# Modulated deformable 3x3 convolution with batch norm and ReLU

A Trainium2 kernel in raw Bass, and a series of changes to it. Each change is traced through the code, then its result is given.

Each of 48 blocks covers eight image rows. Stage A convolves a block for its offsets and mask, transposes its rows through the PSUM tensor `xt` into a corner table in DRAM, and computes gather indices and bilinear weights. Stage B has GPSIMD gather corner rows into a three-slot ring, ScalarE and VectorE blend them, and TensorE transpose the blend and multiply it by the weights into `acc`, after which ScalarE applies batch norm and ReLU. Stage A of the first image runs ahead, and afterwards stage A of block b+12 is woven into stage B of block b. Hand-placed semaphores with cumulative counts order all engines and DMAs.

## The inputs

The reference program's inputs, by name, type and shape:

~~~text
x: float32 [4, 256, 96, 96]
L0_conv_w_off: float32 [27, 256, 3, 3]
L0_conv_b_off: float32 [27]
L0_conv_w: float32 [256, 256, 3, 3]
L0_conv_gamma: float32 [256]
L0_conv_beta: float32 [256]
L0_conv_mean: float32 [256]
L0_conv_var: float32 [256]
~~~

## The kernel

This version passes the check below.

~~~python
import numpy as np
import concourse.bass as bass
from concourse import mybir
from contextlib import ExitStack
N, C, O, H, W = 4, 256, 256, 96, 96
TAPS = 9
EPS = 1e-5
P = 128
HALVES = C // P
ROWS = 8
PIX = ROWS * W
VISITS = ROWS // 2
TILES = PIX // P
TRI = 3
GROUPS = TILES // TRI
GPIX = TRI * P
GROWS = GPIX // W
BPI = H // ROWS
BLOCKS = N * BPI
TRIPLES = GROUPS * TAPS
TW = W + 2
TH = H + 1
NOFF = 3 * TAPS
RING = 3
CORNERS = 4
IDX = TILES * TAPS
WTS = IDX * CORNERS
DXP = 32
def shape_constants():
    ident = np.eye(P, dtype=np.float32)
    sel = np.zeros((3 * DXP, NOFF), np.float32)
    for dx in range(3):
        sel[dx * DXP + np.arange(NOFF), np.arange(NOFF)] = 1.0
    tap = np.arange(TAPS)
    kxy = np.broadcast_to(np.concatenate([tap % 3 - 1, tap // 3 - 1]), (P, 2 * TAPS)).astype(np.float32)
    lane, blk, tile = np.meshgrid(np.arange(P), np.arange(BLOCKS), np.arange(TILES), indexing="ij")
    pix = tile * P + lane
    gxy = np.stack([pix % W, (blk % BPI) * ROWS + pix // W], -1).astype(np.float32)
    return {"ident": ident, "sel": sel, "kxy": np.ascontiguousarray(kxy),
            "gxy": np.ascontiguousarray(gxy.reshape(P, BLOCKS * TILES * 2))}
def build(nc, x, w_off, b_off, w, gamma, beta, mean, var, ident_in, sel_in, kxy_in, gxy_in, out):
    f32, i32, u32 = mybir.dt.float32, mybir.dt.int32, mybir.dt.uint32
    ALU = mybir.AluOpType
    ACT = mybir.ActivationFunctionType
    ds = bass.ds
    tables = [nc.dram_tensor(f"corner_table{n}", (TH * TW, 2 * C), f32, kind="Internal").ap() for n in range(N)]
    ctx = ExitStack()
    with ctx:
        def sb(name, shape, dt=f32):
            return ctx.enter_context(nc.sbuf_tensor(name, shape, dt))
        def pb(name, shape):
            return ctx.enter_context(nc.psum_tensor(name, shape, f32))
        def sem(name):
            return ctx.enter_context(nc.semaphore(name))
        ident = sb("ident", [P, P])
        sel = sb("sel", [3 * DXP, NOFF])
        kxy = sb("kxy", [P, 2 * TAPS])
        gxy = sb("gxy", [P, BLOCKS * TILES * 2])
        zeros = sb("zeros", [P, 2 * C])
        w_cko = sb("w_cko", [P, HALVES * TAPS, O])
        woff_c = sb("woff_c", [P, HALVES * 3, 3 * DXP])
        boff = sb("boff", [P, NOFF])
        bn = sb("bn", [P, 4, HALVES])
        bn_t = sb("bn_t", [P, 4, HALVES])
        bn_scale = sb("bn_scale", [P, HALVES])
        bn_bias = sb("bn_bias", [P, HALVES])
        xbuf = [sb(f"xbuf{i}", [P, HALVES, (ROWS + 2) * W]) for i in range(2)]
        trow = [sb(f"trow{i}", [W, ROWS, C]) for i in range(2)]
        zc = sb("zc", [3 * DXP, GROWS, W])
        om = sb("om", [P, TILES, NOFF])
        mask = sb("mask", [P, TILES, TAPS])
        pos = sb("pos", [P, TILES, 2, TAPS])
        pos_i = sb("pos_i", [P, TILES, 2, TAPS], i32)
        base = sb("base", [P, TILES, 2, TAPS])
        above = sb("above", [P, TILES, 2, TAPS])
        frac1 = sb("frac1", [P, TILES, 2, TAPS])
        frac0 = sb("frac0", [P, TILES, 2, TAPS])
        my = sb("my", [P, 2, TILES, TAPS])
        idx_all = sb("idx_all", [P, BLOCKS * IDX], u32)
        wts_all = sb("wts_all", [P, BLOCKS * WTS])
        idx_cur = [sb(f"idx_cur{i}", [P, IDX], u32) for i in range(2)]
        wts_cur = [sb(f"wts_cur{i}", [P, WTS]) for i in range(2)]
        corners = sb("corners", [P, RING, TRI, CORNERS * C])
        val = [sb(f"val{i}", [P, TRI, C]) for i in range(2)]
        val_c = [sb(f"val_c{i}", [P, HALVES, GPIX]) for i in range(2)]
        out_sb = [sb(f"out_sb{i}", [P, HALVES, GPIX]) for i in range(2)]
        acc = [pb(f"acc{i}", [P, 512]) for i in range(HALVES)]
        vt = [pb(f"vt{i}", [P, HALVES, 512]) for i in range(2)]
        zo = pb("zo", [P, 512])
        xt = pb("xt", [P, 2, C])
        flat_ring = corners[:, :, :, :].rearrange("p r t c -> p (r t c)")
        w_raw = flat_ring[:, 0:HALVES * C * TAPS].rearrange("p (h c k) -> p h c k", h=HALVES, k=TAPS)
        woff_raw = flat_ring[0:NOFF, HALVES * C * TAPS:(HALVES + 1) * C * TAPS].rearrange("p (c k) -> p c k", k=TAPS)
        loaded = sem("loaded")
        filled = sem("filled")
        padded = sem("padded")
        woff_done = sem("woff_done")
        w_turned = sem("w_turned")
        w_copied = sem("w_copied")
        bn_root = sem("bn_root")
        setup_step = sem("setup_step")
        setup_done = sem("setup_done")
        x_loaded = [sem(f"x_loaded{i}") for i in range(2)]
        xt_ready = sem("xt_ready")
        xt_free = sem("xt_free")
        rows_free = sem("rows_free")
        table_written = sem("table_written")
        z_ready = sem("z_ready")
        z_free = sem("z_free")
        zc_ready = sem("zc_ready")
        om_ready = sem("om_ready")
        om_full = sem("om_full")
        mask_ready = sem("mask_ready")
        math_step = sem("math_step")
        cur_ready = sem("cur_ready")
        gathered = [sem(f"gathered{i}") for i in range(RING)]
        turns = sem("turns")
        product = sem("product")
        mixed = sem("mixed")
        transposed = sem("transposed")
        evicted = sem("evicted")
        multiplied = sem("multiplied")
        acc_free = sem("acc_free")
        out_free = sem("out_free")
        stored = [sem(f"stored{i}") for i in range(GROUPS)]
        N_LOADS = 12
        LOADED = 16 * N_LOADS
        MIX = 3 * TRI
        W_BANKS = HALVES * TAPS // 2
        block = ctx.enter_context(nc.Block())
        x_v = x.rearrange("n (h c) r w -> n c h (r w)", c=P)
        out_v = out.rearrange("n (h o) r w -> n o h (r w)", o=P)
        table_v = [t.rearrange("(y x) (d c) -> x y d c", x=TW, d=2) for t in tables]
        @block.sync
        def _(sp):
            def load_rows(img, i):
                buf, done = xbuf[i % 2], x_loaded[i % 2]
                src = x_v[ds(img, 1)].rearrange("n c h r -> (n c) h r")
                r0 = i * ROWS * W
                zero_row = zeros[:, 0:HALVES * W].rearrange("p (h w) -> p h w", h=HALVES)
                top = src[:, :, r0 - W:r0] if i > 0 else zero_row
                bottom = src[:, :, r0 + PIX:r0 + PIX + W] if i < BPI - 1 else zero_row
                sp.dma_start(buf[:, :, 0:W], top).then_inc(done, 16)
                sp.dma_start(buf[:, :, W:W + PIX], src[:, :, r0:r0 + PIX]).then_inc(done, 16)
                sp.dma_start(buf[:, :, W + PIX:], bottom).then_inc(done, 16)
            def stage_a(img, a, i, next_img):
                t = table_v[img]
                sp.wait_ge(xt_free, 1 + VISITS * (a + 1))
                if a > 0:
                    sp.wait_ge(table_written, 32 * a)
                sp.sem_inc(rows_free, 1)
                y = i * ROWS + 1
                sp.dma_start(t[1:1 + W, y:y + ROWS, 0, :], trow[i % 2][:, :, :]).then_inc(table_written, 16)
                sp.dma_start(t[1:1 + W, y - 1:y - 1 + ROWS, 1, :], trow[i % 2][:, :, :]).then_inc(table_written, 16)
                if next_img is not None:
                    sp.wait_ge(xt_ready, VISITS * (a + 1))
                    load_rows(next_img, (i + 2) % BPI)
            def store(img, b, i, h):
                g = GROUPS * b + h
                sp.wait_ge(acc_free, g + 2)
                if g > 0:
                    sp.wait_ge(stored[1 - h], 16 * ((g + 1) // 2))
                sp.sem_inc(out_free, 1)
                dst = out_v[ds(img, 1)].rearrange("n o h r -> (n o) h r")
                r0 = i * PIX + h * GPIX
                sp.dma_start(dst[:, :, r0:r0 + GPIX], out_sb[h][:, :, :]).then_inc(stored[h], 16)
            def stage_a_next(a_img, a, i):
                n = a_img if i + 2 < BPI else a_img + 1
                return n if n < N else None
            sp.sem_inc(rows_free, 1)
            sp.sem_inc(out_free, 1)
            sp.wait_ge(filled, 1)
            load_rows(0, 0)
            sp.dma_start(ident[:, :], ident_in).then_inc(loaded, 16)
            sp.dma_start(woff_raw, w_off.rearrange("o c a b -> o c (a b)")).then_inc(loaded, 16)
            load_rows(0, 1)
            sp.dma_start(sel[:, :], sel_in).then_inc(loaded, 16)
            sp.dma_start(boff[:, :], b_off.rearrange("(a n) -> a n", a=1).broadcast_to([P, NOFF])).then_inc(loaded, 16)
            sp.dma_start(kxy[:, :], kxy_in).then_inc(loaded, 16)
            sp.dma_start(gxy[:, :], gxy_in).then_inc(loaded, 16)
            for j, v in enumerate((gamma, beta, mean, var)):
                sp.dma_start(bn[:, j, :], v.rearrange("(h p) -> p h", p=P),
                             allow_slow_non_contiguous=True).then_inc(loaded, 16)
            for h in range(HALVES):
                sp.dma_start(w_raw[:, h], w[h * P:(h + 1) * P].rearrange("o c a b -> o c (a b)")).then_inc(loaded, 16)
            for n in range(N):
                t = table_v[n]
                sp.dma_start(t[1:1 + W, 0, 0, :], zeros[0:W, 0:C]).then_inc(padded, 16)
                sp.dma_start(t[1:1 + W, TH - 1, 1, :], zeros[0:W, 0:C]).then_inc(padded, 16)
                for col in (0, TW - 1):
                    sp.dma_start(t[col, :, :, :].rearrange("y d c -> y (d c)"), zeros[0:TH, :]).then_inc(padded, 16)
            for i in range(BPI):
                stage_a(0, i, i, stage_a_next(0, i, i))
            for m in range(N):
                for i in range(BPI):
                    b = m * BPI + i
                    store(m, b, i, 0)
                    if m + 1 < N:
                        stage_a(m + 1, b + BPI, i, stage_a_next(m + 1, b + BPI, i))
                    store(m, b, i, 1)
            for h in range(GROUPS):
                sp.wait_ge(stored[h], 16 * BLOCKS)
            sp.wait_ge(table_written, 32 * BLOCKS)
            sp.wait_ge(padded, 16 * 4 * N)
        @block.gpsimd
        def _(pool):
            nc.gpsimd.memset(zeros[:, :], 0.0).then_inc(filled, 1)
            nc.gpsimd.memset(woff_c[:, :, :], 0.0).then_inc(filled, 1)
            nc.gpsimd.memset(zc[:, :, :], 0.0).then_inc(filled, 1)
            pool.wait_ge(padded, 16 * 4 * N)
            pool.wait_ge(setup_done, 1)
            for m in range(N):
                with pool.Fori(0, BPI // 2) as pair:
                    for par in range(2):
                        b = pair * 2 + (m * BPI + par)
                        if m + 1 < N:
                            pool.wait_ge(table_written, (b + BPI) * 32)
                        else:
                            pool.wait_ge(table_written, BLOCKS * 32)
                        pool.wait_ge(cur_ready, b + 1)
                        for s in range(TRIPLES):
                            slot, tap, h = s % RING, s % TAPS, s // TAPS
                            for j in range(TRI):
                                col = (TRI * h + j) * TAPS + tap
                                pool.wait_ge(mixed, b * (TRIPLES * MIX) + (MIX * s + 7 + j))
                                pool.sem_inc(turns, 1)
                                nc.gpsimd.indirect_dma_start(
                                    out=corners[:, slot, j, :], out_offset=None,
                                    in_=tables[m],
                                    in_offset=bass.IndirectOffsetOnAxis(ap=idx_cur[par][:, col:col + 1], axis=0),
                                ).then_inc(gathered[slot], 16)
        @block.scalar
        def _(act):
            def copy_rows(a, par, part):
                if part == 0:
                    act.wait_ge(rows_free, a + 1)
                for v in range(part * VISITS // 2, (part + 1) * VISITS // 2):
                    act.wait_ge(xt_ready, a * VISITS + (v + 1))
                    nc.scalar.copy(trow[par][:, 2 * v:2 * v + 2, :], xt[0:W, :, :]).then_inc(xt_free, 1)
            def sigmoid(a):
                act.wait_ge(om_full, a + 1)
                nc.scalar.activation(mask[:, :, :], om[:, :, 2 * TAPS:3 * TAPS], ACT.Sigmoid).then_inc(mask_ready, 1)
            def first_product(b, par, s):
                slot, tap, h = s % RING, s % TAPS, s // TAPS
                t1 = b * TRIPLES + s + 1
                if s == 0:
                    act.wait_ge(cur_ready, b + 1)
                act.wait_ge(gathered[slot], b * (48 * TRIPLES // RING) + 48 * (s // RING + 1))
                act.wait_ge(transposed, t1)
                for j in range(TRI):
                    col = ((TRI * h + j) * TAPS + tap) * CORNERS
                    nc.scalar.activation(val[s % 2][:, j, :], corners[:, slot, j, 0:C], ACT.Copy,
                                         scale=wts_cur[par][:, col:col + 1]).then_inc(product, 1)
            def evict(b, s):
                t1 = b * TRIPLES + s + 1
                act.wait_ge(transposed, t1 + 2)
                act.wait_ge(multiplied, t1)
                nc.scalar.copy(val_c[s % 2][:, :, :], vt[s % 2][:, :, 0:GPIX]).then_inc(evicted, 1)
            def finish_group(b, h):
                act.wait_ge(multiplied, b * TRIPLES + (TAPS * (h + 1) + 2))
                act.wait_ge(out_free, b * GROUPS + (h + 1))
                nc.scalar.activation(out_sb[h][:, 0, :], acc[0][:, 0:GPIX], ACT.Relu,
                                     bias=bn_bias[:, 0:1], scale=bn_scale[:, 0:1])
                nc.scalar.activation(out_sb[h][:, 1, :], acc[1][:, 0:GPIX], ACT.Relu,
                                     bias=bn_bias[:, 1:2], scale=bn_scale[:, 1:2]).then_inc(acc_free, 1)
            def stage_b(b, par, with_a, last):
                for s in range(TRIPLES):
                    if s + 1 < TRIPLES:
                        first_product(b, par, s + 1)
                    elif not last:
                        first_product(b + 1, 1 - par, 0)
                    evict(b, s)
                    if s % TAPS == TAPS - 1:
                        finish_group(b, s // TAPS)
                    if with_a and s == 3:
                        copy_rows(b + BPI, par, 0)
                    if with_a and s == 9:
                        copy_rows(b + BPI, par, 1)
                    if with_a and s == 12:
                        sigmoid(b + BPI)
            act.sem_inc(xt_free, 1)
            act.sem_inc(evicted, 2)
            act.sem_inc(acc_free, 1)
            with act.Fori(0, BPI // 2) as pair:
                for par in range(2):
                    a = pair * 2 + par
                    copy_rows(a, par, 0)
                    copy_rows(a, par, 1)
                    sigmoid(a)
            act.wait_ge(loaded, LOADED)
            act.wait_ge(setup_step, 1)
            nc.scalar.activation(bn_t[:, 1, :], bn_t[:, 0, :], ACT.Sqrt).then_inc(bn_root, 1)
            act.wait_ge(setup_done, 1)
            first_product(0, 0, 0)
            with act.Fori(0, (BLOCKS - BPI) // 2) as pair:
                for par in range(2):
                    stage_b(pair * 2 + par, par, True, False)
            with act.Fori((BLOCKS - BPI) // 2, BLOCKS // 2 - 1) as pair:
                for par in range(2):
                    stage_b(pair * 2 + par, par, False, False)
            stage_b(BLOCKS - 2, 0, False, False)
            stage_b(BLOCKS - 1, 1, False, True)
        @block.vector
        def _(dve):
            def shift_partials(a, part):
                dve.wait_ge(z_ready, a * 2 + (part + 1))
                z = zo[0:3 * DXP, 0:GPIX].rearrange("p (r w) -> p r w", w=W)
                nc.vector.tensor_copy(zc[0:DXP, :, 1:W], z[0:DXP, :, 0:W - 1])
                nc.vector.tensor_copy(zc[DXP:2 * DXP, :, :], z[DXP:2 * DXP, :, :])
                nc.vector.tensor_copy(zc[2 * DXP:3 * DXP, :, 0:W - 1],
                                      z[2 * DXP:3 * DXP, :, 1:W]).then_inc(zc_ready, 1)
            def take_offsets(a, part):
                dve.wait_ge(om_ready, a * 2 + (part + 1))
                op = nc.vector.tensor_tensor(
                    om[:, TRI * part:TRI * (part + 1), :],
                    zo[:, GPIX:GPIX + TRI * NOFF].rearrange("p (t n) -> p t n", n=NOFF),
                    boff[:, :].unsqueeze(1).broadcast_to([P, TRI, NOFF]), ALU.add)
                op.then_inc(z_free, 1)
            MATH = 18
            def coordinates(a):
                done = [0]
                def step(ins):
                    done[0] += 1
                    ins.then_inc(math_step, 1)
                    dve.wait_ge(math_step, a * MATH + done[0])
                om_xy = om[:, :, 0:2 * TAPS]
                pos_f = pos[:, :, :, :].rearrange("p t d k -> p t (d k)")
                flat = [v[:, :, :, :].rearrange("p t d k -> p (t d k)") for v in (pos, pos_i, base, above, frac1, frac0)]
                pos1, posi1, base1, above1, frac11, frac01 = flat
                grid = gxy[:, ds(a * (TILES * 2), TILES * 2)].rearrange("p (t d) -> p t d", d=2)
                dve.wait_ge(z_free, a * 2 + 3)
                dve.sem_inc(om_full, 1)
                step(nc.vector.tensor_tensor(pos_f, om_xy, kxy[:, :].unsqueeze(1).broadcast_to([P, TILES, 2 * TAPS]), ALU.add))
                step(nc.vector.tensor_tensor(pos[:, :, :, :], pos[:, :, :, :],
                                             grid.unsqueeze(3).broadcast_to([P, TILES, 2, TAPS]), ALU.add))
                step(nc.vector.tensor_scalar(pos1, pos1, -1.0, float(H), ALU.max, ALU.min))
                step(nc.vector.tensor_copy(posi1, pos1))
                step(nc.vector.tensor_copy(base1, posi1))
                step(nc.vector.tensor_tensor(above1, base1, pos1, ALU.is_gt))
                step(nc.vector.tensor_tensor(base1, base1, above1, ALU.subtract))
                step(nc.vector.tensor_scalar(base1, base1, float(H - 1), None, ALU.min))
                step(nc.vector.tensor_tensor(frac11, pos1, base1, ALU.subtract))
                step(nc.vector.tensor_scalar(frac01, frac11, -1.0, 1.0, ALU.mult, ALU.add))
                bx, by = base[:, :, 0, :], base[:, :, 1, :]
                step(nc.vector.tensor_scalar(above[:, :, 0, :], by, float(TW), float(TW + 1), ALU.mult, ALU.add))
                idx = idx_all[:, ds(a * IDX, IDX)].rearrange("p (t k) -> p t k", k=TAPS)
                step(nc.vector.tensor_tensor(idx, above[:, :, 0, :], bx, ALU.add))
                dve.wait_ge(mask_ready, a + 1)
                step(nc.vector.tensor_tensor(my[:, 0], frac0[:, :, 1, :], mask[:, :, :], ALU.mult))
                step(nc.vector.tensor_tensor(my[:, 1], frac1[:, :, 1, :], mask[:, :, :], ALU.mult))
                wq = wts_all[:, ds(a * WTS, WTS)].rearrange("p (t k q) -> p t k q", k=TAPS, q=CORNERS)
                for q in range(CORNERS):
                    fx = (frac0, frac1)[q // 2][:, :, 0, :]
                    step(nc.vector.tensor_tensor(wq[:, :, :, q], my[:, q % 2], fx, ALU.mult))
                assert done[0] == MATH
            def take_block(b, par):
                nc.vector.tensor_copy(idx_cur[par][:, :], idx_all[:, ds(b * IDX, IDX)])
                nc.vector.tensor_copy(wts_cur[par][:, :], wts_all[:, ds(b * WTS, WTS)]).then_inc(cur_ready, 1)
            def mix(b, par, s):
                slot, tap, h = s % RING, s % TAPS, s // TAPS
                for q in range(1, CORNERS):
                    for j in range(TRI):
                        if q == 1:
                            dve.wait_ge(product, b * (TRIPLES * TRI) + (TRI * s + j + 1))
                        else:
                            dve.wait_ge(mixed, b * (TRIPLES * MIX) + (27 + MIX * s + TRI * (q - 2) + j + 1))
                        col = ((TRI * h + j) * TAPS + tap) * CORNERS + q
                        nc.vector.scalar_tensor_tensor(
                            val[s % 2][:, j, :], corners[:, slot, j, q * C:(q + 1) * C], wts_cur[par][:, col:col + 1],
                            val[s % 2][:, j, :], ALU.mult, ALU.add).then_inc(mixed, 1)
            def stage_b(b, par, with_a, last):
                for s in range(TRIPLES):
                    mix(b, par, s)
                    if with_a and s == 2:
                        shift_partials(b + BPI, 0)
                    if with_a and s == 5:
                        take_offsets(b + BPI, 0)
                    if with_a and s == 7:
                        shift_partials(b + BPI, 1)
                    if with_a and s == 10:
                        take_offsets(b + BPI, 1)
                    if with_a and s == 12:
                        coordinates(b + BPI)
                    if s == 13 and not last:
                        take_block(b + 1, 1 - par)
            dve.sem_inc(z_free, 1)
            dve.sem_inc(mixed, RING * MIX)
            dve.sem_inc(w_copied, 2)
            dve.wait_ge(filled, 3)
            dve.wait_ge(woff_done, 1)
            nc.vector.tensor_copy(
                woff_c[:, :, :].rearrange("p g (x n) -> p g x n", x=3)[:, :, :, 0:NOFF],
                vt[0][:, 0, 0:HALVES * TAPS * NOFF].rearrange("p (g x n) -> p g x n", x=3, n=NOFF)).then_inc(w_copied, 1)
            dve.wait_ge(loaded, LOADED)
            with dve.Fori(0, BPI // 2) as pair:
                for par in range(2):
                    a = pair * 2 + par
                    for part in range(2):
                        shift_partials(a, part)
                        take_offsets(a, part)
                    coordinates(a)
            take_block(0, 0)
            steps = [0]
            def step(ins):
                steps[0] += 1
                ins.then_inc(setup_step, 1)
                dve.wait_ge(setup_step, steps[0])
            step(nc.vector.tensor_scalar(bn_t[:, 0, :], bn[:, 3, :], EPS, None, ALU.add))
            for k in range(W_BANKS):
                dve.wait_ge(w_turned, k + 1)
                nc.vector.tensor_copy(w_cko[:, 2 * k:2 * k + 2, :].rearrange("p g o -> p (g o)"),
                                      vt[1][:, k % 2, :]).then_inc(w_copied, 1)
            dve.wait_ge(bn_root, 1)
            v_e, root, y, t2 = (bn_t[:, j, :] for j in range(4))
            step(nc.vector.reciprocal(y, root))
            step(nc.vector.tensor_tensor(t2, y, y, ALU.mult))
            step(nc.vector.tensor_tensor(t2, t2, v_e, ALU.mult))
            step(nc.vector.tensor_scalar(t2, t2, -0.5, 1.5, ALU.mult, ALU.add))
            step(nc.vector.tensor_tensor(y, y, t2, ALU.mult))
            step(nc.vector.tensor_tensor(bn_scale[:, :], bn[:, 0, :], y, ALU.mult))
            step(nc.vector.tensor_tensor(t2, bn[:, 2, :], bn_scale[:, :], ALU.mult))
            nc.vector.tensor_tensor(bn_bias[:, :], bn[:, 1, :], t2, ALU.subtract).then_inc(setup_done, 1)
            with dve.Fori(0, (BLOCKS - BPI) // 2) as pair:
                for par in range(2):
                    stage_b(pair * 2 + par, par, True, False)
            with dve.Fori((BLOCKS - BPI) // 2, BLOCKS // 2 - 1) as pair:
                for par in range(2):
                    stage_b(pair * 2 + par, par, False, False)
            stage_b(BLOCKS - 2, 0, False, False)
            stage_b(BLOCKS - 1, 1, False, True)
        @block.tensor
        def _(pe):
            def convolve(a, par, part):
                if part == 0:
                    pe.wait_ge(x_loaded[par], (a - par) * 24 + 48)
                pe.wait_ge(z_free, a * 2 + (part + 1))
                for g in range(HALVES * 3):
                    half, ky = g // 3, g % 3
                    r = part * GROWS + ky
                    mm = nc.tensor.matmul(zo[0:3 * DXP, 0:GPIX], woff_c[:, g, :],
                                          xbuf[par][:, half, r * W:(r + GROWS) * W],
                                          start=(g == 0), stop=(g == HALVES * 3 - 1))
                mm.then_inc(z_ready, 1)
            def turn_rows(a, par, part):
                for v in range(part * VISITS // 2, (part + 1) * VISITS // 2):
                    pe.wait_ge(xt_free, a * VISITS + (v + 1))
                    for j in range(2):
                        for half in range(HALVES):
                            r = 2 * v + j + 1
                            mm = nc.tensor.transpose(xt[0:W, j, half * P:(half + 1) * P],
                                                     xbuf[par][:, half, r * W:(r + 1) * W], ident[:, :])
                    mm.then_inc(xt_ready, 1)
            def sum_taps(a, part):
                pe.wait_ge(zc_ready, a * 2 + (part + 1))
                zc_f = zc[:, :, :].rearrange("p r w -> p (r w)")
                for j in range(TRI):
                    mm = nc.tensor.matmul(zo[:, GPIX + j * NOFF:GPIX + (j + 1) * NOFF],
                                          zc_f[:, j * P:(j + 1) * P], sel[:, :], start=True, stop=True)
                mm.then_inc(om_ready, 1)
            def transpose_values(b, s):
                t1 = b * TRIPLES + s + 1
                pe.wait_ge(evicted, t1)
                for j in range(TRI):
                    pe.wait_ge(mixed, b * (TRIPLES * MIX) + (27 + MIX * s + 7 + j))
                    for half in range(HALVES):
                        mm = nc.tensor.transpose(vt[s % 2][:, half, j * P:(j + 1) * P],
                                                 val[s % 2][:, j, half * P:(half + 1) * P], ident[:, :])
                mm.then_inc(transposed, 1)
            def multiply(b, s):
                tap, h = s % TAPS, s // TAPS
                pe.wait_ge(evicted, b * TRIPLES + s + 3)
                if tap == 0:
                    pe.wait_ge(acc_free, b * GROUPS + (h + 1))
                for oh in range(HALVES):
                    for half in range(HALVES):
                        mm = nc.tensor.matmul(acc[oh][:, 0:GPIX],
                                              w_cko[:, half * TAPS + tap, oh * P:(oh + 1) * P],
                                              val_c[s % 2][:, half, :],
                                              start=(tap == 0 and half == 0),
                                              stop=(tap == TAPS - 1 and half == HALVES - 1))
                mm.then_inc(multiplied, 1)
            def stage_b(b, par, with_a, last):
                for s in range(TRIPLES):
                    group_end = s % TAPS == TAPS - 1
                    if group_end:
                        multiply(b, s)
                    if s + 1 < TRIPLES:
                        transpose_values(b, s + 1)
                    elif not last:
                        transpose_values(b + 1, 0)
                    if not group_end:
                        multiply(b, s)
                    if with_a and s == 0:
                        convolve(b + BPI, par, 0)
                    if with_a and s == 2:
                        turn_rows(b + BPI, par, 0)
                    if with_a and s == 3:
                        sum_taps(b + BPI, 0)
                    if with_a and s == 5:
                        convolve(b + BPI, par, 1)
                    if with_a and s == 8:
                        turn_rows(b + BPI, par, 1)
                    if with_a and s == 9:
                        sum_taps(b + BPI, 1)
            pe.sem_inc(transposed, 2)
            pe.sem_inc(multiplied, 2)
            pe.wait_ge(loaded, LOADED)
            for half in range(HALVES):
                for k in range(TAPS):
                    col = (half * TAPS + k) * NOFF
                    mm = nc.tensor.transpose(vt[0][:, 0, col:col + NOFF],
                                             woff_raw[:, half * P:(half + 1) * P, k], ident[0:NOFF, 0:NOFF])
            mm.then_inc(woff_done, 1)
            pe.wait_ge(w_copied, 3)
            with pe.Fori(0, BPI // 2) as pair:
                for par in range(2):
                    a = pair * 2 + par
                    for part in range(2):
                        convolve(a, par, part)
                        turn_rows(a, par, part)
                        sum_taps(a, part)
            for k in range(W_BANKS):
                pe.wait_ge(w_copied, 2 + k)
                for j in range(2):
                    half, tap = (2 * k + j) // TAPS, (2 * k + j) % TAPS
                    for oh in range(HALVES):
                        col = j * O + oh * P
                        mm = nc.tensor.transpose(vt[1][:, k % 2, col:col + P],
                                                 w_raw[:, oh, half * P:(half + 1) * P, tap], ident[:, :])
                mm.then_inc(w_turned, 1)
            pe.wait_ge(setup_done, 1)
            transpose_values(0, 0)
            with pe.Fori(0, (BLOCKS - BPI) // 2) as pair:
                for par in range(2):
                    stage_b(pair * 2 + par, par, True, False)
            with pe.Fori((BLOCKS - BPI) // 2, BLOCKS // 2 - 1) as pair:
                for par in range(2):
                    stage_b(pair * 2 + par, par, False, False)
            stage_b(BLOCKS - 2, 0, False, False)
            stage_b(BLOCKS - 1, 1, False, True)
_INS = ["x", "L0_conv_w_off", "L0_conv_b_off", "L0_conv_w", "L0_conv_gamma", "L0_conv_beta",
        "L0_conv_mean", "L0_conv_var"]
def kernel(**inputs):
    import numpy as _np
    import concourse.bacc as _bacc
    from concourse import mybir as _mybir
    from concourse.bass_utils import run_bass_kernel_spmd as _run
    nc = _bacc.Bacc("TRN2", target_bir_lowering=False, num_devices=1)
    arrays, args = {}, []
    given = {name: _np.ascontiguousarray(inputs[name]) for name in _INS}
    for name, a in {**given, **shape_constants()}.items():
        arrays[f"in_{name}"] = a
        args.append(nc.dram_tensor(f"in_{name}", a.shape, _mybir.dt.from_np(a.dtype), kind="ExternalInput").ap())
    out = nc.dram_tensor("out", (N, O, H, W), _mybir.dt.float32, kind="ExternalOutput").ap()
    build(nc, *args, out)
    r = _run(nc, [arrays], core_ids=[0])
    return r.results[0]["out"]
~~~

## The check

Each version is built for the chip and then run in the instruction-level simulator with its race detector on. The run must end, and the outputs must be finite and agree with the reference within bounds. A version can fail by a data race (a PSUM bank conflict among them), a semaphore race, a deadlock, NaN or inf, wrong values, a read of memory that it has not written, or a refusal by the build. The simulator fills memory that was never written with NaN and refuses most reads of bytes that still belong to an earlier tile.

## Change 1, to the kernel above

~~~diff
--- before.py
+++ after.py
@@ -9,7 +9,6 @@
 HALVES = C // P
 ROWS = 8
 PIX = ROWS * W
-VISITS = ROWS // 2
 TILES = PIX // P
 TRI = 3
 GROUPS = TILES // TRI
@@ -114,14 +113,12 @@
         math_step = sem("math_step")
         cur_ready = sem("cur_ready")
         gathered = [sem(f"gathered{i}") for i in range(RING)]
-        turns = sem("turns")
         product = sem("product")
         mixed = sem("mixed")
         transposed = sem("transposed")
         evicted = sem("evicted")
         multiplied = sem("multiplied")
         acc_free = sem("acc_free")
-        out_free = sem("out_free")
         stored = [sem(f"stored{i}") for i in range(GROUPS)]
         N_LOADS = 12
         LOADED = 16 * N_LOADS
@@ -145,22 +142,17 @@
                 sp.dma_start(buf[:, :, W + PIX:], bottom).then_inc(done, 16)
             def stage_a(img, a, i, next_img):
                 t = table_v[img]
-                sp.wait_ge(xt_free, 1 + VISITS * (a + 1))
-                if a > 0:
-                    sp.wait_ge(table_written, 32 * a)
+                sp.wait_ge(xt_free, 2 + ROWS * (a + 1))
+                sp.wait_ge(table_written, 32 * a)
                 sp.sem_inc(rows_free, 1)
                 y = i * ROWS + 1
                 sp.dma_start(t[1:1 + W, y:y + ROWS, 0, :], trow[i % 2][:, :, :]).then_inc(table_written, 16)
                 sp.dma_start(t[1:1 + W, y - 1:y - 1 + ROWS, 1, :], trow[i % 2][:, :, :]).then_inc(table_written, 16)
                 if next_img is not None:
-                    sp.wait_ge(xt_ready, VISITS * (a + 1))
+                    sp.wait_ge(xt_ready, ROWS * (a + 1))
                     load_rows(next_img, (i + 2) % BPI)
             def store(img, b, i, h):
-                g = GROUPS * b + h
-                sp.wait_ge(acc_free, g + 2)
-                if g > 0:
-                    sp.wait_ge(stored[1 - h], 16 * ((g + 1) // 2))
-                sp.sem_inc(out_free, 1)
+                sp.wait_ge(acc_free, 2 + GROUPS * b + h)
                 dst = out_v[ds(img, 1)].rearrange("n o h r -> (n o) h r")
                 r0 = i * PIX + h * GPIX
                 sp.dma_start(dst[:, :, r0:r0 + GPIX], out_sb[h][:, :, :]).then_inc(stored[h], 16)
@@ -168,7 +160,6 @@
                 n = a_img if i + 2 < BPI else a_img + 1
                 return n if n < N else None
             sp.sem_inc(rows_free, 1)
-            sp.sem_inc(out_free, 1)
             sp.wait_ge(filled, 1)
             load_rows(0, 0)
             sp.dma_start(ident[:, :], ident_in).then_inc(loaded, 16)
@@ -222,8 +213,7 @@
                             slot, tap, h = s % RING, s % TAPS, s // TAPS
                             for j in range(TRI):
                                 col = (TRI * h + j) * TAPS + tap
-                                pool.wait_ge(mixed, b * (TRIPLES * MIX) + (MIX * s + 7 + j))
-                                pool.sem_inc(turns, 1)
+                                pool.wait_ge(mixed, b * (TRIPLES * MIX) + MIX * s + 7 + j)
                                 nc.gpsimd.indirect_dma_start(
                                     out=corners[:, slot, j, :], out_offset=None,
                                     in_=tables[m],
@@ -234,9 +224,9 @@
             def copy_rows(a, par, part):
                 if part == 0:
                     act.wait_ge(rows_free, a + 1)
-                for v in range(part * VISITS // 2, (part + 1) * VISITS // 2):
-                    act.wait_ge(xt_ready, a * VISITS + (v + 1))
-                    nc.scalar.copy(trow[par][:, 2 * v:2 * v + 2, :], xt[0:W, :, :]).then_inc(xt_free, 1)
+                for r in range(part * GROWS, (part + 1) * GROWS):
+                    act.wait_ge(xt_ready, a * ROWS + (r + 1))
+                    nc.scalar.copy(trow[par][:, r, :], xt[0:W, r % 2, :]).then_inc(xt_free, 1)
             def sigmoid(a):
                 act.wait_ge(om_full, a + 1)
                 nc.scalar.activation(mask[:, :, :], om[:, :, 2 * TAPS:3 * TAPS], ACT.Sigmoid).then_inc(mask_ready, 1)
@@ -258,7 +248,7 @@
                 nc.scalar.copy(val_c[s % 2][:, :, :], vt[s % 2][:, :, 0:GPIX]).then_inc(evicted, 1)
             def finish_group(b, h):
                 act.wait_ge(multiplied, b * TRIPLES + (TAPS * (h + 1) + 2))
-                act.wait_ge(out_free, b * GROUPS + (h + 1))
+                act.wait_ge(stored[h], b * 16)
                 nc.scalar.activation(out_sb[h][:, 0, :], acc[0][:, 0:GPIX], ACT.Relu,
                                      bias=bn_bias[:, 0:1], scale=bn_scale[:, 0:1])
                 nc.scalar.activation(out_sb[h][:, 1, :], acc[1][:, 0:GPIX], ACT.Relu,
@@ -278,7 +268,7 @@
                         copy_rows(b + BPI, par, 1)
                     if with_a and s == 12:
                         sigmoid(b + BPI)
-            act.sem_inc(xt_free, 1)
+            act.sem_inc(xt_free, 2)
             act.sem_inc(evicted, 2)
             act.sem_inc(acc_free, 1)
             with act.Fori(0, BPI // 2) as pair:
@@ -442,13 +432,11 @@
                                           start=(g == 0), stop=(g == HALVES * 3 - 1))
                 mm.then_inc(z_ready, 1)
             def turn_rows(a, par, part):
-                for v in range(part * VISITS // 2, (part + 1) * VISITS // 2):
-                    pe.wait_ge(xt_free, a * VISITS + (v + 1))
-                    for j in range(2):
-                        for half in range(HALVES):
-                            r = 2 * v + j + 1
-                            mm = nc.tensor.transpose(xt[0:W, j, half * P:(half + 1) * P],
-                                                     xbuf[par][:, half, r * W:(r + 1) * W], ident[:, :])
+                for r in range(part * GROWS, (part + 1) * GROWS):
+                    pe.wait_ge(xt_free, a * ROWS + (r + 1))
+                    for half in range(HALVES):
+                        mm = nc.tensor.transpose(xt[0:W, r % 2, half * P:(half + 1) * P],
+                                                 xbuf[par][:, half, (r + 1) * W:(r + 2) * W], ident[:, :])
                     mm.then_inc(xt_ready, 1)
             def sum_taps(a, part):
                 pe.wait_ge(zc_ready, a * 2 + (part + 1))
~~~

The change passes rows through xt one at a time instead of in pairs, and drops turns and out_free, so finish_group waits on stored[h] directly. Two things are to be checked: whether a turn_rows transpose into one half of xt never overlaps a copy_rows read of the other half in its PSUM bank, and whether out_sb[h] is rewritten only after its previous store has landed.

`xt = pb("xt", [P, 2, C])` holds 2 × 256 fp32 values per partition, 2048 bytes, so both halves share one PSUM bank. `act.sem_inc(xt_free, 2)` starts the count at 2. In block 0, turn_rows waits for 1 before row 0 and for 2 before row 1, so both waits pass before ScalarE has copied anything.

Row 0's last transpose raises `xt_ready` to 1 and releases copy_rows to read `xt[0:W, 0, :]`. TensorE meanwhile goes on to write row 1 into `xt[0:W, 1, :]`. The copy's wait covers row 0's transposes only, and nothing makes row 1 wait for the copy. Under the Trainium skill's PSUM page, two engines on one bank and quadrant collide even on disjoint bytes, and the read may be corrupted. The first pair of rows already races.

Block b's finish_group waits for `stored[h]` at 16*b. Exactly b stores of `out_sb[h]` can have been issued by then, 16 each, because the next needs this group's `acc_free`. That place holds.

Verdict: it fails with a data race.

Result: the version failed with a data race.

~~~text
PsumBankConflict: PSUM bank conflict (core 0): Activation READ(xt) and the earlier PE WRITE(xt) both use PSUM bank 7, partitions 0-31, and nothing orders them: the earlier instruction is PE instruction #28 and engine Activation is only synchronized with PE instructions through #26. Two engines may not access one 2048-byte PSUM bank within the same 32-partition quadrant at the same time, reads included and whether or not their bytes overlap (here partitions 0-95 on PE and 0-95 on Activation): the bank is one single-ported RAM per partition and the hardware does not arbitrate. On trn2 the NEFF runs to completion and NRT reports TRAINIUM_NC_ERROR_TYPE_PSUM_COLLISION (NRT_EXEC_COMPLETED_WITH_ERR, code 1004), a colliding read can return corrupted data and a colliding Activation or DVE write is mostly dropped; measured for every pairing of a PE write, an Activation read or write and a DVE read or write in one block, clean across quadrants and across banks. Order the two with a semaphore wait, or put them on different banks. (neuron-cc's scheduler fences such pairs, in a pass concourse does not run; Tile serializes the accesses to each PSUM bank.)
[cut]
~~~

## Change 2, to the kernel above

~~~diff
--- before.py
+++ after.py
@@ -121,7 +121,6 @@
         evicted = sem("evicted")
         multiplied = sem("multiplied")
         acc_free = sem("acc_free")
-        out_free = sem("out_free")
         stored = [sem(f"stored{i}") for i in range(GROUPS)]
         N_LOADS = 12
         LOADED = 16 * N_LOADS
@@ -146,8 +145,7 @@
             def stage_a(img, a, i, next_img):
                 t = table_v[img]
                 sp.wait_ge(xt_free, 1 + VISITS * (a + 1))
-                if a > 0:
-                    sp.wait_ge(table_written, 32 * a)
+                sp.wait_ge(table_written, 32 * a)
                 sp.sem_inc(rows_free, 1)
                 y = i * ROWS + 1
                 sp.dma_start(t[1:1 + W, y:y + ROWS, 0, :], trow[i % 2][:, :, :]).then_inc(table_written, 16)
@@ -156,11 +154,7 @@
                     sp.wait_ge(xt_ready, VISITS * (a + 1))
                     load_rows(next_img, (i + 2) % BPI)
             def store(img, b, i, h):
-                g = GROUPS * b + h
-                sp.wait_ge(acc_free, g + 2)
-                if g > 0:
-                    sp.wait_ge(stored[1 - h], 16 * ((g + 1) // 2))
-                sp.sem_inc(out_free, 1)
+                sp.wait_ge(acc_free, 2 + GROUPS * b + h)
                 dst = out_v[ds(img, 1)].rearrange("n o h r -> (n o) h r")
                 r0 = i * PIX + h * GPIX
                 sp.dma_start(dst[:, :, r0:r0 + GPIX], out_sb[h][:, :, :]).then_inc(stored[h], 16)
@@ -168,7 +162,6 @@
                 n = a_img if i + 2 < BPI else a_img + 1
                 return n if n < N else None
             sp.sem_inc(rows_free, 1)
-            sp.sem_inc(out_free, 1)
             sp.wait_ge(filled, 1)
             load_rows(0, 0)
             sp.dma_start(ident[:, :], ident_in).then_inc(loaded, 16)
@@ -258,7 +251,7 @@
                 nc.scalar.copy(val_c[s % 2][:, :, :], vt[s % 2][:, :, 0:GPIX]).then_inc(evicted, 1)
             def finish_group(b, h):
                 act.wait_ge(multiplied, b * TRIPLES + (TAPS * (h + 1) + 2))
-                act.wait_ge(out_free, b * GROUPS + (h + 1))
+                act.wait_ge(stored[h], b * 16)
                 nc.scalar.activation(out_sb[h][:, 0, :], acc[0][:, 0:GPIX], ACT.Relu,
                                      bias=bn_bias[:, 0:1], scale=bn_scale[:, 0:1])
                 nc.scalar.activation(out_sb[h][:, 1, :], acc[1][:, 0:GPIX], ACT.Relu,
~~~

The change removes out_free, so that finish_group waits on stored[h] itself and store waits only on acc_free, and it makes the table_written wait in stage_a unconditional. Two things are to be checked: whether stored[h] at b*16 means every earlier DMA out of out_sb[h] has landed, and whether acc_free reaches 2 + GROUPS*b + h only once out_sb[h] is fully written.

Each store of `out_sb[h]` adds 16 to `stored[h]`. Before finish_group(b, h) runs, SP can have issued only the stores of `out_sb[h]` for blocks 0 to b-1, since block b's store of it needs the `acc_free` increment that this very finish_group makes. So b*16 is the full count of b DMAs, with no later one filling it, and every read of `out_sb[h]` has landed. At b = 0 the wait is for 0 and the buffer is fresh.

`acc_free` starts at 1 and gains 1 per group, so group (b, h) brings it to 2 + 2*b + h. The increment sits on the second activation, which writes `out_sb[h][:, 1, :]`; the one writing `out_sb[h][:, 0, :]` precedes it on ScalarE, whose queue the Trainium skill's PSUM page calls strict FIFO. Stores of h = 0 and h = 1 may now be in flight together, but they read different buffers and write different pixels.

With a = 0, `sp.wait_ge(table_written, 32 * a)` asks for 0 and passes; for a > 0 the wait keeps its count.

Verdict: it passes the check.

Result: the version passed the check.

## Change 3, on top of change 2

~~~diff
--- before.py
+++ after.py
@@ -144,14 +144,14 @@
                 sp.dma_start(buf[:, :, W + PIX:], bottom).then_inc(done, 16)
             def stage_a(img, a, i, next_img):
                 t = table_v[img]
-                sp.wait_ge(xt_free, 1 + VISITS * (a + 1))
+                sp.wait_ge(xt_free, 2 + ROWS * (a + 1))
                 sp.wait_ge(table_written, 32 * a)
                 sp.sem_inc(rows_free, 1)
                 y = i * ROWS + 1
                 sp.dma_start(t[1:1 + W, y:y + ROWS, 0, :], trow[i % 2][:, :, :]).then_inc(table_written, 16)
                 sp.dma_start(t[1:1 + W, y - 1:y - 1 + ROWS, 1, :], trow[i % 2][:, :, :]).then_inc(table_written, 16)
                 if next_img is not None:
-                    sp.wait_ge(xt_ready, VISITS * (a + 1))
+                    sp.wait_ge(xt_ready, ROWS * (a + 1))
                     load_rows(next_img, (i + 2) % BPI)
             def store(img, b, i, h):
                 sp.wait_ge(acc_free, 2 + GROUPS * b + h)
~~~

The change raises the counts that stage_a awaits on xt_free and xt_ready from VISITS-based to ROWS-based values, leaving the other engines as they are. Two things are to be checked: whether copy_rows and the initial increment bring xt_free to 2 + ROWS*(a+1) without needing a later rows_free, and whether turn_rows brings xt_ready to ROWS*(a+1) without needing the load_rows behind that wait.

copy_rows still makes VISITS = 4 increments of `xt_free` per block, on top of ScalarE's initial 1. After block 0 the count is 5, and after sigmoid(0) ScalarE reaches copy_rows for block 1, which first waits for `rows_free` at 2. SP has raised `rows_free` once, before its loads.

The second increment is `sp.sem_inc(rows_free, 1)` in stage_a for a = 0, behind `sp.wait_ge(xt_free, 2 + ROWS * (a + 1))`, which asks for 10. The circle is closed: SP at 5 of 10 needs ScalarE's copies, and ScalarE at 1 of 2 needs SP's increment. TensorE can fill `xt` once more and then stops at `xt_free` 6.

The `xt_ready` wait holds a second fault. For a = 1 it asks for 16, four blocks of 4, yet block 3's convolve needs `x_loaded[1]` at 96, and the load that supplies it stands behind that wait; `xt_ready` would stop at 12. The `xt_free` wait of a = 0 comes earlier on SP, so it is met first.

Verdict: it deadlocks.

Result: the version deadlocked.

~~~text
DeadlockException: Deadlock detected!
simulate(): machine quiescent with 26 timeline(s) still parked — deadlock:
  Core 0: ACT waits for SP, SP waits for ACT.
  The program has branches, so an instruction said to be still to come may never run.
  Core 0: ACT is stuck at I-11755 (FusedRegOps, just before kernel.py:232): rows_free (Sem113) is 1 and must be >= 2. SP I-90 (EventSemaphore, just before kernel.py:151) would add 1, but SP is stuck at it; 47 more instructions would add to it.
  Core 0: SP is stuck at I-90 (EventSemaphore, just before k
~~~
